# A change to a kernel

A Trainium2 kernel in raw Bass. Each change is traced through the code before it is run; then its result is given, and at the end why.

## The inputs

From the reference program:

~~~python
kernel_name = 'mk_adj_preln_d2_adj_128_95fbd6'
_drawn_inputs = setup_inputs
def setup_inputs(seed: int = 0):
    np.random.seed(seed)
    _w = jnp.asarray
    def _rec_inputs():
        import jax
        import jax.numpy as jnp
        _gk = jax.random.key(seed)
        x = -0.000929 + 1 * jax.random.normal(jax.random.fold_in(_gk, 1), (8192, 128), jnp.float32)
        _a = jax.random.bernoulli(jax.random.fold_in(_gk, 2), 0.00195312, (8192, 8192))
        _a = jnp.logical_or(_a, jnp.swapaxes(_a, -1, -2))
        _a = jnp.logical_or(_a, jnp.eye(8192, dtype=bool))
        adj = _a.astype(jnp.int32)
        return x, adj
    x, adj = _rec_inputs()
    def _L0_gnn_setup():
        import jax
        import jax.numpy as jnp
        import numpy as np
        from jax import lax
        N = 8192
        F = 128
        CHUNK = 64
        key = jax.random.key(seed)
        kx, ka = jax.random.split(key)
        X = jax.random.normal(kx, (N, F), dtype=jnp.float32)
        adj = jax.random.randint(ka, (N, N), 0, 2, dtype=jnp.int32)
        return {'X': X, 'adj': adj}
    _L0_gnn_all = _L0_gnn_setup()
    _L0_gnn_in = {k: v for k, v in _L0_gnn_all.items() if k in ()}
    del _L0_gnn_all
    def _L1_gnn_setup():
        import jax, jax.numpy as jnp
        import numpy as np
        NEG_INF = -9000000000000000.0
        ALPHA = 0.2
        key = jax.random.key(seed)
        k1, k2, k3, k4 = jax.random.split(key, 4)
        N, F_IN, H, D = (8192, 128, 4, 32)
        h = jax.random.normal(k1, (N, F_IN), dtype=jnp.float32)
        adj = jax.random.randint(k2, (N, N), 0, 2, dtype=jnp.int32)
        W = jax.random.normal(k3, (F_IN, H * D), dtype=jnp.float32) * (1.0 / np.sqrt(F_IN))
        a = jax.random.normal(k4, (1, H, 2 * D), dtype=jnp.float32)
        return {'h': h, 'adj': adj, 'W': W, 'a': a}
    _L1_gnn_all = _L1_gnn_setup()
    _L1_gnn_in = {k: v for k, v in _L1_gnn_all.items() if k in ('W', 'a', )}
    del _L1_gnn_all
    return {
        "x": x,
        "adj": adj,
        "L1_gnn_W": _L1_gnn_in["W"],
        "L1_gnn_a": _L1_gnn_in["a"],
    }
def setup_inputs(seed=0):
    import zlib
    import numpy as np
    out = dict(_drawn_inputs(seed))
    spreads = {}
    factors = {}
    for name, (base, spread) in spreads.items():
        noise = np.random.default_rng([zlib.crc32(name.encode()), seed]).standard_normal(out[name].shape)
        drawn = base * np.exp(spread * noise) if base else spread * noise
        out[name] = jnp.asarray(drawn.astype(out[name].dtype))
    for name, factor in factors.items():
        out[name] = (out[name] * factor).astype(out[name].dtype)
    return out
~~~

## The kernel

This version passes the check below. Parts that the changes do not touch are left out, as marked.

~~~python
from contextlib import ExitStack
import concourse.bass as bass
import concourse.mybir as mybir
NODES = 8192
FEAT = 128
HEADS = 4
HDIM = FEAT // HEADS
ROWS = 128
TILES = NODES // ROWS
CHUNK = 128
CHUNKS = NODES // CHUNK
SLOTS = 64
ROUNDS = SLOTS // 8
GROW = FEAT + HEADS
WINDOW = 8
PLACES = WINDOW * ROWS
LEAD = WINDOW + 1
COUNT, NODE, NODE1 = SLOTS, SLOTS + 1, SLOTS + 2
RECORD = SLOTS + 3
LEVELS = [*range(26, 46), 48, 52, 56, 60, 64]
DIGIT = 128
BLOCK = SLOTS
BLOCKS = NODES // BLOCK
EPS = 1e-5
SLOPE = 0.2
MASKED = 9.0e15
PAD_SCORE = -1.0e17
ALL = 16
def gnn_program(nc, x, adj, weight, attn, out):
    f32, bf16, i32, u32 = mybir.dt.float32, mybir.dt.bfloat16, mybir.dt.int32, mybir.dt.uint32
    ALU, ACT, AX = mybir.AluOpType, mybir.ActivationFunctionType, mybir.AxisListType
    node_table = nc.dram_tensor("node_table", (NODES + 1, FEAT), f32).ap()
    attn_table = nc.dram_tensor("attn_table", (NODES + 1, GROW), f32).ap()
    mid = nc.dram_tensor("mid", (NODES, FEAT), f32).ap()
    ctx = ExitStack()
    with ctx:
        def sb(name, shape, dt=f32):
            return ctx.enter_context(nc.sbuf_tensor(name, shape, dt))
        def ps(name, shape):
            return ctx.enter_context(nc.psum_tensor(name, shape, f32))
        def sem(name):
            return ctx.enter_context(nc.semaphore(name))
        adj_in = [sb(f"adj_in{b}", [ROWS, NODES], i32) for b in range(2)]
        keys = sb("keys", [ROWS, NODES], bf16)
        gath = [sb(f"gath{b}", [ROWS, SLOTS, GROW]) for b in range(2)]
        records = sb("records", [ROWS, TILES, RECORD], u32)
        stage = [sb(f"stage{s}", [ROWS, RECORD], u32) for s in range(4)]
        built = sb("built", [ROWS, WINDOW, RECORD])
        node_number = sb("node_number", [ROWS, TILES, 2])
        tie = sb("tie", [ROWS, WINDOW])
        sort_key = sb("sort_key", [ROWS, WINDOW])
        int_space = [sb(f"int_space{d}", [ROWS, max(CHUNKS * 8, WINDOW * RECORD)], u32) for d in range(2)]
        built_int, digit_int = (v[:, 0:WINDOW * RECORD].rearrange("p (k r) -> p k r", r=RECORD) for v in int_space)
        cand, cand_base = (v[:, 0:CHUNKS * 8].bitcast(f32).rearrange("p (c k) -> p c k", k=8) for v in int_space)
        digits = [sb(f"digits{d}", [ROWS, WINDOW, RECORD], bf16) for d in range(2)]
        place = sb("place", [ROWS, WINDOW])
        place_number = sb("place_number", [ROWS, PLACES], mybir.dt.int16)
        onehot = sb("onehot", [ROWS, WINDOW, PLACES], bf16)
        key_diag = onehot[:, 0:2, :].rearrange("p k n -> p (k n)").bitcast(f32).rearrange("p (k r) -> p k r", r=ROWS)
        column_number = sb("column_number", [ROWS, CHUNK], bf16)
        chunk_base = sb("chunk_base", [ROWS, CHUNKS])
        is_nb = sb("is_nb", [ROWS, SLOTS])
        square_sum = sb("square_sum", [ROWS, TILES])
        listed = sb("listed", [ROWS, TILES])
        x_t = [sb(f"x_t{b}", [ROWS, FEAT]) for b in range(2)]
        mid_t = [sb(f"mid_t{b}", [ROWS, FEAT]) for b in range(2)]
        row_t = [sb(f"row_t{b}", [ROWS, GROW]) for b in range(2)]
        src_score = sb("src_score", [ROWS, TILES, HEADS])
# ... lines 69 to 79 left out
        quarter = sb("quarter", [ROWS, 1])
        ones = sb("ones", [ROWS, ROWS])
        ident = sb("ident", [ROWS, ROWS])
        w_cat = sb("w_cat", [FEAT, FEAT + 2 * HEADS])
# ... lines 84 to 102 left out
        part_sum = sb("part_sum", [ROWS, HEADS])
        p_keys = ps("p_keys", [ROWS, PLACES])
        p_sorted = ps("p_sorted", [ROWS, WINDOW, ROWS])
        p_T = ps("p_T", [FEAT, ROWS])
        p_row = ps("p_row", [ROWS, FEAT + 2 * HEADS])
# ... lines 108 to 125 left out
        wT_done = sem("wT_done")
        wT_copied = sem("wT_copied")
        wa_done = sem("wa_done")
        w_ready = sem("w_ready")
        adj_loaded = [sem(f"adj_loaded{b}") for b in range(2)]
        cast_done = sem("cast_done")
        squares_done = sem("squares_done")
        keys_used = sem("keys_used")
        build_step = sem("build_step")
        diag_made = sem("diag_made")
        keys_spread = sem("keys_spread")
        onehots_made = sem("onehots_made")
        sorted_done = sem("sorted_done")
        records_made = sem("records_made")
        list_ready = sem("list_ready")
        dve_holds = sem("dve_holds")
        gathered = [sem(f"gathered{b}") for b in range(2)]
        buffers_free = sem("buffers_free")
        max_made = sem("max_made")
        pool_holds = sem("pool_holds")
        post_step = sem("post_step")
        tile_var = sem("tile_var")
        tile_std = sem("tile_std")
        shift_made = sem("shift_made")
        mid_made = sem("mid_made")
# ... lines 151 to 193 left out
        class Tile:
            def __init__(self, v, j):
                self.v, self.j = v, j
                self.number = WINDOW * v + j
                self.half = (WINDOW // 2) * v + j // 2
                self.b, self.s, self.k = j % 2, j % 4, j % WINDOW
                self.window = v + j // WINDOW
            def plus(self, d):
                return Tile(self.v, self.j + d)
        def tile_of(rows, t):
            return rows[bass.ds(t, 1), :, :].rearrange("o p f -> (o p) f")
        def column(tensor, t):
            return tensor[:, bass.ds(t, 1), :].rearrange("p o c -> p (o c)")
        def stepper(engine, semaphore):
            count = [0]
            engine.sem_clear(semaphore)
            def step(ins):
                count[0] += 1
                ins.then_inc(semaphore, 1)
                engine.wait_ge(semaphore, count[0])
            return step
        def steps(engine, body):
            for j in range(LEAD):
                body(Tile(0, j), None)
            turns = (TILES - 2 * WINDOW) // WINDOW
            with engine.Fori(0, turns) as v:
                for j in range(WINDOW):
                    body(Tile(v, j + LEAD), Tile(v, j))
            for j in range(turns * WINDOW, TILES):
                body(Tile(0, j + LEAD) if j + LEAD < TILES else None, Tile(0, j))
        def sorted_tiles(engine, body, per_turn=WINDOW):
            with engine.Fori(0, TILES // WINDOW - 1) as v:
                for j in range(WINDOW):
                    body(Tile(v, j))
            for j in range(TILES - WINDOW, TILES):
                body(Tile(0, j))
        def level_of(slot):
            return max([level for level in LEVELS if level <= slot], default=0)
        def by_level(engine, length, levels, body):
            if len(levels) == 1:
                body(levels[0])
                return
            mid_level = len(levels) // 2
            with engine.If(length <= levels[mid_level - 1]):
                by_level(engine, length, levels[:mid_level], body)
            with engine.Else():
                by_level(engine, length, levels[mid_level:], body)
        def longest(engine, s):
            return engine.value_load(stage[s][0:1, COUNT:COUNT + 1], min_val=0, max_val=SLOTS)
        @block.sync
        def _(sp):
            sp.sem_inc(squares_done, 2)
            def load_adj(n):
                sp.wait_ge(squares_done, n.number + 1)
                sp.dma_start(adj_in[n.b][:], tile_of(adj_rows, n.number)).then_inc(adj_loaded[n.b], ALL)
            load_adj(Tile(0, 0))
            sp.dma_start(all_x, x.rearrange("(t p) f -> p t f", p=ROWS)).then_inc(all_x_loaded, ALL)
            load_adj(Tile(0, 1))
            sp.dma_start(w_cat[:, 0:FEAT], weight).then_inc(weights_loaded, ALL)
            sp.wait_ge(a_zeroed, 1)
            for h in range(HEADS):
                for col, lo in ((h, HDIM), (HEADS + h, 0)):
                    sp.dma_start(a_blocks[h * HDIM:(h + 1) * HDIM, col:col + 1],
                                 attn[0, h, lo:lo + HDIM].unsqueeze(1)).then_inc(a_loaded, ALL)
            def turn(n, q):
                if n is not None and not (isinstance(n.v, int) and n.number + 2 >= TILES):
                    load_adj(n.plus(2))
                if q is None and n.number == 1:
                    sp.wait_ge(nodes_relued, TILES // 4)
                    sp.dma_start(node_table[1:NODES + 1, :].rearrange("(t p) f -> p t f", p=ROWS), all_x).then_inc(nodes_stored, ALL)
                if q is not None:
                    sp.wait_ge(mid_made, q.number + 1)
                    sp.dma_start(tile_of(mid_rows, q.number), mid_t[q.b][:]).then_inc(mid_stored[q.b], ALL)
            steps(sp, turn)
            for b in range(2):
                sp.wait_ge(mid_stored[b], ALL * (1 + TILES // 2))
            sp.wait_ge(verdict, 1)
            bad_rows = sp.value_load(bad_count[0:1, 0:1], min_val=0, max_val=ROWS)
            with sp.If(bad_rows == 0):
                sp.sem_inc(out_made, 2)
                def load_mid(q):
                    sp.wait_ge(out_made, q.number + 1)
                    sp.dma_start(mid_t[q.b][:], tile_of(mid_rows, q.number)).then_inc(mid_loaded[q.b], ALL)
                sorted_tiles(sp, load_mid)
            with sp.Else():
                def dense_blocks(t_all, rows_of, width):
                    with sp.Fori(0, BLOCKS // 2) as c2:
                        for b in range(2):
                            n = t_all * BLOCKS + 2 * c2 + b
                            sp.wait_ge(dense_free, n + 1)
                            src = rows_of[bass.ds(2 * c2 + b, 1), :, :].rearrange("o k f -> (o k) f")
                            sp.dma_start(gath[b][:, :, 0:width], src.unsqueeze(0).to_broadcast([ROWS, BLOCK, width])).then_inc(dense_loaded[b], ALL)
                for b in range(2):
# ... lines 287 to 303 left out
                    sp.wait_ge(out_made, t + 1)
                    sp.dma_start(tile_of(out_rows, t), out_t[0][:]).then_inc(dense_out_stored, ALL)
                sp.wait_ge(dense_out_stored, ALL * (1 + TILES))
        @block.gpsimd
        def _(pool):
            pool.memset(a_blocks[:], 0.0).then_inc(a_zeroed, 1)
            def numbers(tensor, pattern, base, step):
                pool.iota(tensor, pattern=pattern, base=base, channel_multiplier=step,
                          allow_small_or_imprecise_dtypes=True).then_inc(const_made, 1)
            numbers(column_number[:], [[1, CHUNK]], 1, 0)
            numbers(chunk_base[:], [[CHUNK, CHUNKS]], 0, 0)
            numbers(node_number[:], [[ROWS, TILES], [1, 2]], 0, 1)
            numbers(place_number[:], [[1, PLACES]], 0, 0)
            numbers(tie[:], [[ROWS, WINDOW]], 0, 1)
            pool.memset(ident[:], 0.0).then_inc(const_made, 1)
            pool.wait_ge(const_made, 6)
            pool.affine_select(out=ident[:], in_=ident[:], compare_op=ALU.not_equal, fill=1.0, base=0,
                               pattern=[[-1, ROWS]], channel_multiplier=1).then_inc(const_made, 1)
            pool.memset(eps_t[:], EPS).then_inc(const_made, 1)
            pool.memset(quarter[:], -0.25).then_inc(const_made, 1)
            pool.memset(ones[:], 1.0).then_inc(const_made, 1)
            pool.memset(pad_row[:, 0:FEAT], 0.0).then_inc(pad_made, 1)
            pool.memset(pad_row[:, FEAT:GROW], PAD_SCORE).then_inc(pad_made, 1)
            pool.wait_ge(pad_made, 2)
            pool.dma_start(node_table[0:1, :], pad_row[:, 0:FEAT]).then_inc(scattered[0], ALL)
# ... lines 329 to 332 left out
            def gather_row(dst, table, s, col, done):
                pool.indirect_dma_start(dst, None, table, bass.IndirectOffsetOnAxis(ap=stage[s][:, col:col + 1], axis=0)).then_inc(done, ALL)
            def gather(table, width, q, done):
                def slots_from(first):
# ... lines 337 to 355 left out
            def gather_max(q):
                pool.wait_ge(buffers_free, q.number + 1)
                pool.sem_inc(pool_holds, 1)
                pool.wait_ge(list_ready, q.number + 1)
                pool.sem_inc(pool_holds, 1)
                gather_row(x_t[q.b][:], x, q.s, NODE, gathered[q.b])
                gather(node_table, FEAT, q, gathered[q.b])
            def scatter_row(q):
                pool.wait_ge(row_made, q.number + 1)
                pool.sem_inc(pool_holds, 1)
                pool.indirect_dma_start(attn_table, bass.IndirectOffsetOnAxis(ap=stage[q.s][:, NODE1:NODE1 + 1], axis=0),
                                        row_t[q.b][:], None).then_inc(scattered[q.b], ALL)
            def turn(q):
                if not (isinstance(q.v, int) and q.number == TILES - 1):
                    gather_max(q.plus(1))
                scatter_row(q)
# ... lines 372 to 375 left out
            with pool.If(bad_rows == 0):
                for b in range(2):
                    pool.wait_ge(scattered[b], ALL * (1 + TILES // 2))
                def gather_attn(q):
                    pool.wait_ge(attn_buffers_free, q.number + 1)
                    pool.sem_inc(pool_holds, 1)
                    pool.wait_ge(stage_ready, q.number + 1)
                    pool.sem_inc(pool_holds, 1)
                    gather(attn_table, GROW, q, attn_gathered[q.b])
                def scatter_out(q):
                    pool.wait_ge(out_ready, q.number + 1)
                    pool.sem_inc(pool_holds, 1)
                    pool.indirect_dma_start(out, bass.IndirectOffsetOnAxis(ap=stage[q.s][:, NODE:NODE + 1], axis=0),
                                            out_t[q.b][:], None).then_inc(scattered[q.b], ALL)
                def attn_turn(q):
                    if not (isinstance(q.v, int) and q.number == TILES - 1):
                        gather_attn(q.plus(1))
                    scatter_out(q)
# ... lines 394 to 396 left out
                    pool.wait_ge(scattered[b], ALL * (1 + TILES))
            with pool.Else():
                pool.nop()
        @block.tensor
        def _(pe):
            pe.wait_ge(const_made, 10)
            pe.wait_ge(weights_loaded, ALL)
            nc.tensor.transpose(p_w[:], w_cat[:, 0:FEAT], ident[:]).then_inc(wT_done, 1)
            pe.wait_ge(wT_copied, 1)
            pe.wait_ge(a_loaded, ALL * 2 * HEADS)
            nc.tensor.matmul(p_a, w_T[:], a_blocks[:], start=True, stop=True).then_inc(wa_done, 1)
            pe.wait_ge(w_ready, 1)
            def sort_window(w):
                pe.wait_ge(diag_made, w + 1)
                diag = key_diag.rearrange("p k r -> p (k r)")
                for c in range(0, PLACES, 512):
                    last = nc.tensor.matmul(p_keys[:, c:c + 512], ones[:], diag[:, c:c + 512], start=True, stop=True)
                last.then_inc(keys_spread, 1)
                pe.wait_ge(records_made, w + 1)
                pe.wait_ge(onehots_made, w + 1)
                terms = [(k, d) for k in range(WINDOW) for d in range(2)]
                for q in range(WINDOW):
                    for k, d in terms:
                        last = nc.tensor.matmul(p_sorted[:, q, 0:RECORD], onehot[:, k, q * ROWS:(q + 1) * ROWS],
                                                digits[d][:, k, :], start=(k, d) == terms[0], stop=(k, d) == terms[-1])
                last.then_inc(sorted_done, 1)
            def project(s):
                pe.wait_ge(tile_normed, s + 1)
                nc.tensor.transpose(p_T[:], normed[:], ident[:]).then_inc(transposed, 1)
                pe.wait_ge(T_copied, s + 1)
                nc.tensor.matmul(p_row[:], normed_T[:], w_cat[:], start=True, stop=True).then_inc(projected, 1)
            def turn(n, q):
                if n is not None and n.k == WINDOW - 1:
                    sort_window(n.window)
                if q is not None:
                    project(q.number)
            steps(pe, turn)
            pe.wait_ge(bad_row_made, 1)
            nc.tensor.matmul(p_bad, bad_row[:], ones[:, 0:1], start=True, stop=True).then_inc(bad_summed, 1)
            pe.wait_ge(verdict, 1)
            bad_rows = pe.value_load(bad_count[0:1, 0:1], min_val=0, max_val=ROWS)
            with pe.If(bad_rows == 0):
                pe.nop()
            with pe.Else():
                with pe.Fori(0, TILES) as t:
                    project(t + TILES)
        @block.scalar
        def _(act):
            act.sem_inc(keys_used, 1)
            act.sem_inc(records_made, 1)
            act.wait_ge(const_made, 10)
            def over_tiles(body, done):
                with act.Fori(0, TILES // 4) as v:
                    for j in range(4):
                        last = body(4 * v + j)
                    last.then_inc(done, 1)
            def input_sums():
                act.wait_ge(all_x_loaded, ALL)
                over_tiles(lambda t: nc.scalar.activation(column(all_sq, t), column(all_x, t), ACT.Copy,
                                                          accum_out=sums[:, bass.ds(t, 1)]), sums_made)
            def input_variances():
                act.wait_ge(neg_mean_made, 1)
                over_tiles(lambda t: nc.scalar.activation(column(all_sq, t), column(all_x, t), ACT.Square, bias=neg_mean[:, bass.ds(t, 1)],
                                                          accum_out=var_sums[:, bass.ds(t, 1)]), var_made)
                act.wait_ge(var_made, TILES // 4)
                nc.scalar.activation(stat_r[:], var_sums[:], ACT.Sqrt, bias=eps_t[:], scale=1.0 / FEAT).then_inc(std_made, 1)
            def input_normed():
                act.wait_ge(shifts_made, 1)
                over_tiles(lambda t: nc.scalar.activation(column(all_x, t), column(all_x, t), ACT.Relu, bias=shifts[:, bass.ds(t, 1)],
                                                          scale=stat_r[:, bass.ds(t, 1)]), nodes_relued)
            def cast(n):
                act.wait_ge(adj_loaded[n.b], ALL * (n.half + 1))
                act.wait_ge(keys_used, n.number + 1)
                nc.scalar.activation(keys[:], adj_in[n.b][:], ACT.Copy).then_inc(cast_done, 1)
            def square(n):
                act.wait_ge(cast_done, n.number + 1)
                nc.scalar.activation(adj_in[n.b][:].bitcast(f32), adj_in[n.b][:], ACT.Square, bias=quarter[:],
                                     accum_out=square_sum[:, bass.ds(n.number, 1)]).then_inc(squares_done, 1)
            def norm_and_row(t, s, b, stored, value):
                act.wait_ge(tile_var, s + 1)
                nc.scalar.activation(std[:], mean_var[:, 1:2], ACT.Sqrt, bias=eps_t[:]).then_inc(tile_std, 1)
                act.wait_ge(shift_made, s + 1)
                nc.scalar.activation(normed[:], mid_t[b][:], ACT.Relu, bias=shift[:], scale=rstd[:]).then_inc(tile_normed, 1)
                act.wait_ge(transposed, s + 1)
                nc.scalar.activation(normed_T[:], p_T[:], ACT.Copy).then_inc(T_copied, 1)
                act.wait_ge(projected, s + 1)
                act.wait_ge(stored, value)
                nc.scalar.activation(row_t[b][:], p_row[:, 0:GROW], ACT.Copy)
                nc.scalar.activation(column(src_score, t), p_row[:, GROW:], ACT.Copy).then_inc(row_made, 1)
            def join_weights():
                act.wait_ge(wT_done, 1)
                nc.scalar.activation(w_T[:], p_w[:], ACT.Copy).then_inc(wT_copied, 1)
                act.wait_ge(wa_done, 1)
                act.wait_ge(weights_loaded, ALL)
                nc.scalar.activation(w_cat[:, FEAT:], p_a, ACT.Copy).then_inc(w_ready, 1)
            cast(Tile(0, 0))
            input_sums()
            square(Tile(0, 0))
            meanwhile = {0: input_variances, 1: input_normed, 2: join_weights}
            def turn(n, q):
                more = n is not None and not (isinstance(n.v, int) and n.number + 1 >= TILES)
                if more:
                    cast(n.plus(1))
                if q is None and n.number in meanwhile:
                    meanwhile[n.number]()
                if n is not None and n.k == WINDOW - 1:
                    act.wait_ge(sorted_done, n.window + 2)
                    nc.scalar.activation(records[:, bass.ds(n.window * WINDOW, WINDOW), :], p_sorted[:, :, 0:RECORD],
                                         ACT.Copy).then_inc(records_made, 1)
                if q is not None:
                    norm_and_row(q.number, q.number, q.b, scattered[q.b], ALL * (q.half + 1))
                if more:
                    square(n.plus(1))
            steps(act, turn)
            act.wait_ge(verdict, 1)
            bad_rows = act.value_load(bad_count[0:1, 0:1], min_val=0, max_val=ROWS)
            def elu_exp(t):
                act.wait_ge(neg_made, t + 1)
                nc.scalar.activation(neg_exp[:], neg[:], ACT.Exp).then_inc(neg_exped, 1)
            with act.If(bad_rows == 0):
                with act.Fori(0, TILES) as t:
                    act.wait_ge(score_made, t + 1)
                    nc.scalar.activation(prob[:], score[:], ACT.Exp).then_inc(prob_made, 1)
                    elu_exp(t)
            with act.Else():
                act.sem_inc(dense_row_stored, ALL)
                for b in range(2):
                    act.wait_ge(scattered[b], ALL * (1 + TILES // 2))
# ... lines 525 to 533 left out
        def _(dve):
            V = nc.vector
            dve.sem_inc(buffers_free, 2)
            dve.sem_inc(sorted_done, 1)
            for b in range(2):
                dve.sem_inc(mid_stored[b], ALL)
            step = stepper(dve, setup)
            step(V.memset(score[:], 0.0))
            dve.wait_ge(const_made, 10)
            def input_means():
                dve.wait_ge(sums_made, TILES // 4)
                V.tensor_scalar(neg_mean[:], sums[:], -1.0 / FEAT, None, ALU.mult).then_inc(neg_mean_made, 1)
            def input_shifts():
                step = stepper(dve, setup)
                dve.wait_ge(std_made, 1)
                step(V.reciprocal(stat_r[:], stat_r[:]))
                V.tensor_tensor(shifts[:], neg_mean[:], stat_r[:], ALU.mult).then_inc(shifts_made, 1)
            def build(n):
# ... lines 552 to 556 left out
                for c in range(CHUNKS):
                    last = V.max(cand[:, c, :], by_chunk[:, c, :])
                last.then_inc(keys_used, 1)
                dve.wait_ge(keys_used, n.number + 2)
                base_b = chunk_base[:].unsqueeze(2).to_broadcast([ROWS, CHUNKS, 8])
                step(V.scalar_tensor_tensor(cand_base, cand, 0.0, base_b, ALU.is_gt, ALU.mult))
                step(V.tensor_tensor(cand, cand, cand_base, ALU.add))
                flat = cand.rearrange("p c k -> p (c k)")
                for r in range(ROUNDS):
                    eight = built[:, n.k, 8 * r:8 * r + 8]
                    step(V.max(eight, flat))
                    if r < ROUNDS - 1:
                        step(V.match_replace(flat, eight, flat, 0.0))
                step(V.tensor_scalar(is_nb[:], built[:, n.k, 0:SLOTS], 0.0, 0.0, ALU.is_gt, ALU.add,
                                     accum_out=built[:, n.k, COUNT:COUNT + 1]))
            def rank_window(w):
                step = stepper(dve, build_step)
                first = w * WINDOW
                V.tensor_copy(listed[:, bass.ds(first, WINDOW)], built[:, :, COUNT])
                V.tensor_copy(built[:, :, NODE:NODE1 + 1], node_number[:, bass.ds(first, WINDOW), :])
                step(V.scalar_tensor_tensor(sort_key[:], built[:, :, COUNT], float(PLACES), tie[:], ALU.mult, ALU.add))
                dve.wait_ge(sorted_done, w + 1)
                V.tensor_tensor(key_diag, ident[:].unsqueeze(1).to_broadcast([ROWS, WINDOW, ROWS]),
                                sort_key[:].unsqueeze(2).to_broadcast([ROWS, WINDOW, ROWS]), ALU.mult).then_inc(diag_made, 1)
                dve.wait_ge(keys_spread, w + 1)
                for k in range(WINDOW):
                    last = V.tensor_scalar(onehot[:, k, :], p_keys[:], sort_key[:, k:k + 1], 0.0, ALU.is_gt, ALU.add,
                                           accum_out=place[:, k:k + 1])
                step(last)
                for k in range(WINDOW):
                    V.tensor_scalar(onehot[:, k, :], place_number[:], place[:, k:k + 1], None, ALU.is_equal)
                step(V.tensor_copy(built_int, built[:]))
                for d, bits in enumerate((NODES * 2 - DIGIT, DIGIT - 1)):
                    step(V.tensor_scalar(digit_int, built_int, bits, None, ALU.bitwise_and))
                    step(V.tensor_copy(digits[d][:], digit_int))
                dve.sem_inc(onehots_made, 1)
            def stage_record(q):
                dve.wait_ge(records_made, q.window + 2)
                if not (isinstance(q.v, int) and q.number < 4):
                    dve.wait_ge(scattered[q.b], ALL * q.half)
                V.tensor_copy(stage[q.s][:], column(records, q.number)).then_inc(list_ready, 1)
            def post(s, b, stored_before, step):
                dve.wait_ge(mid_stored[b], stored_before)
                V.tensor_tensor(mid_t[b][:], x_t[b][:], nb_max[:], ALU.add).then_inc(mid_made, 1)
                dve.wait_ge(mid_made, s + 1)
                step(V.bn_stats(bn[:], mid_t[b][:]))
                V.bn_aggr(mean_var[:], bn[:]).then_inc(tile_var, 1)
                dve.wait_ge(tile_std, s + 1)
                step(V.reciprocal(rstd[:], std[:]))
                V.scalar_tensor_tensor(shift[:], mean_var[:, 0:1], -1.0, rstd[:], ALU.mult, ALU.mult).then_inc(shift_made, 1)
# ... lines 607 to 609 left out
            def landed(b, done, dmas):
                dve.reg_add(expected[b], expected[b], ALL * dmas)
                dve.wait_ge(done, dve.snap(expected[b]))
                dve.sem_inc(dve_holds, 1)
            def maximum(q):
                step = stepper(dve, post_step)
                dve.wait_ge(list_ready, q.number + 1)
                dve.sem_inc(dve_holds, 1)
                length = longest(dve, q.s)
                def with_slots(slots):
                    landed(q.b, gathered[q.b], slots + 1)
                    V.tensor_reduce(nb_max[:], gath[q.b][:, 0:slots, 0:FEAT].rearrange("p k f -> p f k"),
                                    AX.X, ALU.max).then_inc(max_made, 1)
                by_level(dve, length, LEVELS, with_slots)
                dve.wait_ge(max_made, q.number + 1)
                post(q.number, q.b, ALL * (q.half + 1), step)
                dve.wait_ge(mid_made, q.number + 1)
                dve.sem_inc(buffers_free, 1)
            def turn(n, q):
                if n is not None:
                    build(n)
                    if n.k == WINDOW - 1:
                        rank_window(n.window)
                if q is None:
                    if n.number in (0, 1):
                        (input_means, input_shifts)[n.number]()
                    if n.number == WINDOW - 1:
                        for j in range(2):
                            stage_record(Tile(0, j))
                    return
                maximum(q)
                if not (isinstance(q.v, int) and q.number + 2 >= TILES):
                    stage_record(q.plus(2))
            steps(dve, turn)
            step = stepper(dve, check_step)
            dve.wait_ge(squares_done, TILES + 2)
            step(V.tensor_scalar(bad[:], listed[:], 0.5, NODES / 16, ALU.mult, ALU.add))
            step(V.tensor_tensor(bad[:], bad[:], square_sum[:], ALU.not_equal))
            step(V.tensor_scalar(empty[:], listed[:], 0.0, None, ALU.is_equal))
            step(V.tensor_tensor(bad[:], bad[:], empty[:], ALU.max))
            step(V.tensor_reduce(bad_row[:], bad[:], AX.X, ALU.max))
            dve.sem_inc(bad_row_made, 1)
            dve.wait_ge(bad_summed, 1)
            V.tensor_copy(bad_count[:], p_bad).then_inc(verdict, 1)
            dve.wait_ge(verdict, 1)
            bad_rows = dve.value_load(bad_count[0:1, 0:1], min_val=0, max_val=ROWS)
            def finish(t, b, step, stored, value):
                step(V.reciprocal(total[:], total[:]))
                agg_h = agg[:].rearrange("p (h d) -> p h d", h=HEADS)
                step(V.tensor_tensor(agg_h, agg_h, total[:].unsqueeze(2).to_broadcast([ROWS, HEADS, HDIM]), ALU.mult))
                V.tensor_scalar(neg[:], agg[:], 0.0, None, ALU.min).then_inc(neg_made, 1)
                step(V.scalar_tensor_tensor(pos[:], agg[:], 0.0, mid_t[b][:], ALU.max, ALU.add))
                dve.wait_ge(neg_exped, t + 1)
                dve.wait_ge(stored, value)
                return V.scalar_tensor_tensor(out_t[b][:], neg_exp[:], -1.0, pos[:], ALU.add, ALU.add)
            def scores(t, b, slots, step):
                dst = gath[b][:, 0:slots, FEAT:GROW].rearrange("p k h -> p h k")
                e = score[:, :, 0:slots]
                step(V.tensor_tensor(e, dst, column(src_score, t).unsqueeze(2).to_broadcast([ROWS, HEADS, slots]), ALU.add))
                step(V.scalar_tensor_tensor(e, e, SLOPE, e, ALU.mult, ALU.max))
            def weigh(b, slots, step, into):
                g = gath[b][:, 0:slots, 0:FEAT]
                w = prob[:, :, 0:slots].rearrange("p h k -> p k h").unsqueeze(3).to_broadcast([ROWS, slots, HEADS, HDIM])
                g_h = g.rearrange("p k (h d) -> p k h d", h=HEADS)
                step(V.tensor_tensor(g_h, g_h, w, ALU.mult))
                return V.tensor_reduce(into[:], g.rearrange("p k f -> p f k"), AX.X, ALU.add)
            with dve.If(bad_rows == 0):
                dve.sem_inc(attn_buffers_free, 2)
                for b in range(2):
                    dve.reg_mov(expected[b], 0)
                def stage_list(q):
                    dve.wait_ge(scattered[q.b], ALL * (TILES // 2 + q.half))
                    V.tensor_copy(stage[q.s][:], column(records, q.number)).then_inc(stage_ready, 1)
                def attend(q):
                    t, b = q.number, q.b
                    dve.wait_ge(stage_ready, t + 1)
                    dve.sem_inc(dve_holds, 1)
                    length = longest(dve, q.s)
                    def with_slots(slots):
                        step = stepper(dve, attn_step)
                        landed(b, attn_gathered[b], slots)
                        e = score[:, :, 0:slots]
                        scores(t, b, slots, step)
                        step(V.tensor_reduce(peak[:], e, AX.X, ALU.max))
                        V.tensor_tensor(e, e, peak[:].unsqueeze(2).to_broadcast([ROWS, HEADS, slots]), ALU.subtract).then_inc(score_made, 1)
                        dve.wait_ge(prob_made, t + 1)
                        V.tensor_reduce(total[:], prob[:, :, 0:slots], AX.X, ALU.add)
                        weigh(b, slots, step, agg).then_inc(agg_made, 1)
                    by_level(dve, length, LEVELS, with_slots)
                    dve.wait_ge(agg_made, t + 1)
                    dve.sem_inc(attn_buffers_free, 1)
                    step = stepper(dve, attn_step)
                    dve.wait_ge(mid_loaded[b], ALL * (q.half + 1))
                    finish(t, b, step, scattered[b], ALL * (1 + TILES // 2 + q.half)).then_inc(out_ready, 1)
                    dve.wait_ge(out_ready, t + 1)
                    dve.sem_inc(out_made, 1)
                for b in range(2):
                    dve.wait_ge(scattered[b], ALL * (1 + TILES // 2))
                for j in range(2):
                    stage_list(Tile(0, j))
                def attn_turn(q):
                    if not (isinstance(q.v, int) and q.number + 2 >= TILES):
                        stage_list(q.plus(2))
                    attend(q)
                sorted_tiles(dve, attn_turn)
            with dve.Else():
                mask = adj_in[0][:].bitcast(f32)
                dve.sem_inc(dense_free, 2)
                dve.sem_inc(dense_mask_free, 1)
                dve.sem_inc(dense_out_stored, ALL)
                with dve.Fori(0, TILES) as t:
                    step = stepper(dve, dense_step)
                    dve.wait_ge(dense_adj_loaded, ALL * (t + 1))
                    step(V.tensor_scalar(mask, adj_in[0][:], 0.0, None, ALU.not_equal))
                    step(V.memset(nb_max[:], 0.0))
                    with dve.Fori(0, BLOCKS // 2) as c2:
                        for b in range(2):
                            step = stepper(dve, dense_step)
                            dve.wait_ge(dense_loaded[b], ALL * (t * (BLOCKS // 2) + c2 + 1))
                            g = gath[b][:, :, 0:FEAT]
                            m = mask[:, bass.ds((2 * c2 + b) * BLOCK, BLOCK)].unsqueeze(2).to_broadcast([ROWS, BLOCK, FEAT])
                            step(V.tensor_tensor(g, g, m, ALU.mult))
                            step(V.tensor_reduce(part[:], g.rearrange("p k f -> p f k"), AX.X, ALU.max))
                            step(V.tensor_tensor(nb_max[:], nb_max[:], part[:], ALU.max))
                            dve.sem_inc(dense_free, 1)
                    step = stepper(dve, post_step)
                    dve.wait_ge(dense_x_loaded, ALL * (t + 1))
                    post(t + TILES, 0, ALL * (1 + TILES // 2 + t), step)
                    dve.sem_inc(dense_mask_free, 1)
                agg_h = agg[:].rearrange("p (h d) -> p h d", h=HEADS)
                with dve.Fori(0, TILES) as t:
# ... lines 741 to 774 left out
def kernel(x, adj, L1_gnn_W, L1_gnn_a):
    import numpy as np
    import concourse.bacc as bacc
    from concourse.bass_utils import run_bass_kernel_spmd
    arrays = {"x": np.asarray(x), "adj": np.asarray(adj), "weight": np.asarray(L1_gnn_W), "attn": np.asarray(L1_gnn_a)}
    nc = bacc.Bacc("TRN2", target_bir_lowering=False, num_devices=1)
    args = [nc.dram_tensor(n, a.shape, mybir.dt.from_np(a.dtype), kind="ExternalInput").ap() for n, a in arrays.items()]
    out = nc.dram_tensor("out", (NODES, FEAT), mybir.dt.float32, kind="ExternalOutput").ap()
    gnn_program(nc, *args, out)
    return run_bass_kernel_spmd(nc, [arrays], core_ids=[0]).results[0]["out"]
~~~

## The check

Each version is built for the chip and then run in the instruction-level simulator with its race detector on. The run must end, and the outputs must be finite and agree with the reference within bounds. A version can fail by a data race, a semaphore race, a deadlock, NaN or inf, wrong values, a read of memory that it has not written, or a refusal by the build. The simulator fills memory that was never written with NaN and refuses most reads of bytes that still belong to an earlier tile.

## Change 1, to the kernel above

~~~diff
--- before.py
+++ after.py
@@ -14,7 +14,7 @@
 GROW = FEAT + HEADS
 WINDOW = 8
 PLACES = WINDOW * ROWS
-LEAD = WINDOW + 1
+LEAD = WINDOW + 2
 COUNT, NODE, NODE1 = SLOTS, SLOTS + 1, SLOTS + 2
 RECORD = SLOTS + 3
 LEVELS = [*range(26, 46), 48, 52, 56, 60, 64]
@@ -53,7 +53,7 @@
         built_int, digit_int = (v[:, 0:WINDOW * RECORD].rearrange("p (k r) -> p k r", r=RECORD) for v in int_space)
         cand, cand_base = (v[:, 0:CHUNKS * 8].bitcast(f32).rearrange("p (c k) -> p c k", k=8) for v in int_space)
         digits = [sb(f"digits{d}", [ROWS, WINDOW, RECORD], bf16) for d in range(2)]
-        place = sb("place", [ROWS, WINDOW])
+        standing = sb("standing", [ROWS, WINDOW])
         place_number = sb("place_number", [ROWS, PLACES], mybir.dt.int16)
         onehot = sb("onehot", [ROWS, WINDOW, PLACES], bf16)
         key_diag = onehot[:, 0:2, :].rearrange("p k n -> p (k n)").bitcast(f32).rearrange("p (k r) -> p k r", r=ROWS)
@@ -135,6 +135,9 @@
         diag_made = sem("diag_made")
         keys_spread = sem("keys_spread")
         onehots_made = sem("onehots_made")
+        standing_made = sem("standing_made")
+        squares_made = sem("squares_made")
+        digits_made = sem("digits_made")
         sorted_done = sem("sorted_done")
         records_made = sem("records_made")
         list_ready = sem("list_ready")
@@ -258,7 +261,7 @@
             def turn(n, q):
                 if n is not None and not (isinstance(n.v, int) and n.number + 2 >= TILES):
                     load_adj(n.plus(2))
-                if q is None and n.number == 1:
+                if q is None and n.number == 5:
                     sp.wait_ge(nodes_relued, TILES // 4)
                     sp.dma_start(node_table[1:NODES + 1, :].rearrange("(t p) f -> p t f", p=ROWS), all_x).then_inc(nodes_stored, ALL)
                 if q is not None:
@@ -313,7 +316,7 @@
             numbers(column_number[:], [[1, CHUNK]], 1, 0)
             numbers(chunk_base[:], [[CHUNK, CHUNKS]], 0, 0)
             numbers(node_number[:], [[ROWS, TILES], [1, 2]], 0, 1)
-            numbers(place_number[:], [[1, PLACES]], 0, 0)
+            numbers(place_number[:], [[2, PLACES]], 1 - PLACES, 0)
             numbers(tie[:], [[ROWS, WINDOW]], 0, 1)
             pool.memset(ident[:], 0.0).then_inc(const_made, 1)
             pool.wait_ge(const_made, 6)
@@ -413,6 +416,7 @@
                     last = nc.tensor.matmul(p_keys[:, c:c + 512], ones[:], diag[:, c:c + 512], start=True, stop=True)
                 last.then_inc(keys_spread, 1)
                 pe.wait_ge(records_made, w + 1)
+                pe.wait_ge(digits_made, w + 1)
                 pe.wait_ge(onehots_made, w + 1)
                 terms = [(k, d) for k in range(WINDOW) for d in range(2)]
                 for q in range(WINDOW):
@@ -472,6 +476,22 @@
                 act.wait_ge(cast_done, n.number + 1)
                 nc.scalar.activation(adj_in[n.b][:].bitcast(f32), adj_in[n.b][:], ACT.Square, bias=quarter[:],
                                      accum_out=square_sum[:, bass.ds(n.number, 1)]).then_inc(squares_done, 1)
+            def sort_places(w):
+                act.wait_ge(keys_spread, w + 1)
+                for k in range(WINDOW):
+                    last = nc.scalar.activation(onehot[:, k, :], p_keys[:], ACT.Sign, scale=-1.0, bias=sort_key[:, k:k + 1],
+                                                accum_out=standing[:, k:k + 1])
+                last.then_inc(standing_made, 1)
+                act.wait_ge(standing_made, w + 1)
+                for k in range(WINDOW):
+                    last = nc.scalar.activation(onehot[:, k, :], place_number[:], ACT.Square, bias=standing[:, k:k + 1])
+                last.then_inc(squares_made, 1)
+                act.wait_ge(squares_made, w + 1)
+                nc.scalar.activation(onehot[:], onehot[:], ACT.Relu, scale=-1.0, bias=ones[:, 0:1]).then_inc(onehots_made, 1)
+            def take_records(w):
+                act.wait_ge(sorted_done, w + 2)
+                nc.scalar.activation(records[:, bass.ds(w * WINDOW, WINDOW), :], p_sorted[:, :, 0:RECORD],
+                                     ACT.Copy).then_inc(records_made, 1)
             def norm_and_row(t, s, b, stored, value):
                 act.wait_ge(tile_var, s + 1)
                 nc.scalar.activation(std[:], mean_var[:, 1:2], ACT.Sqrt, bias=eps_t[:]).then_inc(tile_std, 1)
@@ -490,23 +510,22 @@
                 act.wait_ge(weights_loaded, ALL)
                 nc.scalar.activation(w_cat[:, FEAT:], p_a, ACT.Copy).then_inc(w_ready, 1)
             cast(Tile(0, 0))
-            input_sums()
             square(Tile(0, 0))
-            meanwhile = {0: input_variances, 1: input_normed, 2: join_weights}
+            meanwhile = {0: input_sums, 2: input_variances, 4: input_normed, 6: join_weights}
             def turn(n, q):
                 more = n is not None and not (isinstance(n.v, int) and n.number + 1 >= TILES)
                 if more:
                     cast(n.plus(1))
                 if q is None and n.number in meanwhile:
                     meanwhile[n.number]()
-                if n is not None and n.k == WINDOW - 1:
-                    act.wait_ge(sorted_done, n.window + 2)
-                    nc.scalar.activation(records[:, bass.ds(n.window * WINDOW, WINDOW), :], p_sorted[:, :, 0:RECORD],
-                                         ACT.Copy).then_inc(records_made, 1)
                 if q is not None:
                     norm_and_row(q.number, q.number, q.b, scattered[q.b], ALL * (q.half + 1))
+                if n is not None and n.k == WINDOW - 1:
+                    sort_places(n.window)
                 if more:
                     square(n.plus(1))
+                if n is not None and n.k == WINDOW - 1:
+                    take_records(n.window)
             steps(act, turn)
             act.wait_ge(verdict, 1)
             bad_rows = act.value_load(bad_count[0:1, 0:1], min_val=0, max_val=ROWS)
@@ -578,18 +597,11 @@
                 dve.wait_ge(sorted_done, w + 1)
                 V.tensor_tensor(key_diag, ident[:].unsqueeze(1).to_broadcast([ROWS, WINDOW, ROWS]),
                                 sort_key[:].unsqueeze(2).to_broadcast([ROWS, WINDOW, ROWS]), ALU.mult).then_inc(diag_made, 1)
-                dve.wait_ge(keys_spread, w + 1)
-                for k in range(WINDOW):
-                    last = V.tensor_scalar(onehot[:, k, :], p_keys[:], sort_key[:, k:k + 1], 0.0, ALU.is_gt, ALU.add,
-                                           accum_out=place[:, k:k + 1])
-                step(last)
-                for k in range(WINDOW):
-                    V.tensor_scalar(onehot[:, k, :], place_number[:], place[:, k:k + 1], None, ALU.is_equal)
                 step(V.tensor_copy(built_int, built[:]))
                 for d, bits in enumerate((NODES * 2 - DIGIT, DIGIT - 1)):
                     step(V.tensor_scalar(digit_int, built_int, bits, None, ALU.bitwise_and))
                     step(V.tensor_copy(digits[d][:], digit_int))
-                dve.sem_inc(onehots_made, 1)
+                dve.sem_inc(digits_made, 1)
             def stage_record(q):
                 dve.wait_ge(records_made, q.window + 2)
                 if not (isinstance(q.v, int) and q.number < 4):
@@ -631,9 +643,11 @@
                     if n.k == WINDOW - 1:
                         rank_window(n.window)
                 if q is None:
-                    if n.number in (0, 1):
-                        (input_means, input_shifts)[n.number]()
-                    if n.number == WINDOW - 1:
+                    if n.number == 1:
+                        input_means()
+                    if n.number == 3:
+                        input_shifts()
+                    if n.number == WINDOW:
                         for j in range(2):
                             stage_record(Tile(0, j))
                     return
~~~

### Trace

1. Hunks in order.
   - `LEAD` goes from 9 to 10.
   - SBUF `place` is replaced by `standing`, same shape [128, 8] f32.
   - Three semaphores are added: `standing_made`, `squares_made`, `digits_made`.
   - SP: the store of `all_x` to `node_table` moves from prologue turn 1 to turn 5.
   - Pool: `place_number` becomes 2p - 1023, int16.
   - PE: `sort_window` gains `pe.wait_ge(digits_made, w + 1)`.
   - ACT: new `sort_places` (reads `p_keys`, `sort_key`, `place_number`, `ones`; writes `onehot`, `standing`) and `take_records`.
   - ACT: startup passes move to turns 0, 2, 4, 6. In `turn`, `norm_and_row` now precedes `sort_places`, and `take_records` ends the turn.
   - DVE: `rank_window` loses the wait on `keys_spread` and both onehot loops, and increments `digits_made` instead of `onehots_made`.
   - DVE: input means move to turn 1, shifts to turn 3, first staging to turn 8.

2. Trip counts with `LEAD` 10. The prologue runs n = 0..9. `turns` = (64-16)/8 = 6, so the loop runs q = 8v+j and n = 8v+j+10, ending at q = 47, n = 57. The tail runs q = 48..63 with n = 58..63 and then None. Every n appears once. The `b` of n is (j+10)%2 = j%2, which matches the parity of its number, and `half` is 4v+(j+10)//2. The indices are consistent. The window end `n.k == 7` falls at n = 7 (q None), then n = 15 with q = 5, n = 23 with q = 13, and so on.

3. Is the new arithmetic right? `Sign(sort_key - p_keys)` summed over 1024 keys gives (lower - greater) = 1023 - 2g for distinct keys, where g is the place. Adding 2p - 1023 gives 2(p-g), whose square is 0 on the match and at least 4 elsewhere. `Relu(1 - sq)` gives 1 or 0. The extremes of `place_number`, -1023 and 1023, fit int16, and bf16 rounding of the squares cannot bring a value of 4 or more below 1. ACT may read PSUM and SBUF, and the [P,1] biases are legal. The values hold.

4. Do the removed waits expose `onehot`? `key_diag` aliases `onehot[:, 0:2]`. ACT first writes after `act.wait_ge(keys_spread, w + 1)`, which follows PE's reads of the diagonal. DVE rewrites `key_diag` only after `dve.wait_ge(sorted_done, w + 1)`, when PE has finished reading the previous window's `onehot`. That wait comes before the `digits` writes too. Inside `sort_places`, `standing_made` and `squares_made` separate the three dependent passes. The buffer handover is closed.

5. `sort_key` is rewritten before the `sorted_done` wait. Can DVE overwrite it for window 1 while ACT still reads it for window 0? ACT runs `sort_places(0)` in turn 7 and `cast(9)` in turn 8, and DVE builds tile 9 only from that cast. The rewrite at n = 15 therefore lies behind window 0's ACT reads.

6. Prologue order.
   - ACT turn 0 does `cast(1)` and `input_sums`; DVE turn 1 does `input_means`.
   - ACT turn 2 does `cast(3)`, which needs `keys_used` 4, meaning builds 0..2 plus the initial 1; then it waits for `neg_mean_made`, already given in DVE turn 1.
   - DVE turn 3 waits for `std_made` from ACT turn 2, and ACT turn 4 waits for `shifts_made`.
   - SP turn 5 waits for `nodes_relued` from ACT turn 4.
   - No cycle appears here. The storage declarations of `all_x` and `all_sq` are left out, so any aliasing cannot be judged.

7. Window 0, turn 7, where q is None. DVE `rank_window(0)` increments `diag_made`, and PE spreads keys to give `keys_spread` 1. ACT has no `norm_and_row` in this turn, so it enters `sort_places(0)` and gives `onehots_made` 1. PE needs `records_made` 1 (the initial increment), `digits_made` 1 and `onehots_made` 1, all given. `sorted_done` becomes 2 with DVE's initial 1, `take_records(0)` passes, and `records_made` becomes 2. DVE's `stage_record` in turn 8 waits for exactly 2. The first window completes.

8. Turns q = 0..4 (n = 10..14) hold no window end. PE runs `project(0)` to `project(4)`, leaving `transposed` at 5. No printed line pre-increments that semaphore, and ACT waits for s+1 each time, in step with PE.

9. Turn n = 15, q = 5. Does the new ACT order agree with PE's? PE's `turn`, unchanged, reads `sort_window(n.window)` and then `project(q.number)`. In `sort_window(1)` PE waits for `diag_made` 2, which DVE gives from `rank_window(1)` before `maximum(5)`. PE spreads the keys, making `keys_spread` 2. `records_made` is 2 and DVE brings `digits_made` to 2. PE then stops at `pe.wait_ge(onehots_made, w + 1)`, needing 2 with the value at 1.

10. Who supplies the second `onehots_made`? DVE's `dve.sem_inc(onehots_made, 1)` is removed. The only printed producer is the last activation of `sort_places(1)` on ACT. In the same turn ACT first calls `norm_and_row(5, ...)`. Its early waits can be met: `maximum(5)` on DVE gives `tile_var` 6, ACT gives `tile_std` 6, DVE gives `shift_made` 6, and `normed` is written. The next line is `act.wait_ge(transposed, s + 1)`, a wait for 6.

11. `transposed` 6 comes only from the transpose in `project(5)`. In PE's program that stands behind all of `sort_window(1)`, including the unmet `onehots_made` wait. PE therefore waits for ACT's `sort_places(1)`, and ACT waits for PE's `project(5)`. Could queue behaviour escape this? The Trainium skill's TensorE page allows only weight loads to be pulled ahead of in-flight matmuls; matmuls stay in program order. A transpose is such a matmul, and it sits behind a sequencer wait. The cycle is closed on every schedule.

12. Was this cycle present before? Previously DVE made the onehots in `rank_window(1)`, ahead of `maximum(5)`, and ACT waited for `sorted_done` before `norm_and_row`, matching PE's sort-then-project order. Moving the onehots to ACT behind `norm_and_row`, with PE's order kept, creates the fault. `LEAD` does not avoid it, because every window end after the first pairs with a real q.

13. Weighing. The arithmetic, the `onehot` handover and the prologue show no fault in the printed lines, though `build`, `gather` and the aliases are partly left out. The certain fault is the PE/ACT cycle at n = 15, q = 5. DVE would next stop at `stage_record` of tile 8, wanting `records_made` 3, and the other engines would follow. The forecast is a deadlock in the first loop pass.

Verdict before the run: it deadlocks (chance of passing: 3 in 100).

### Result

The version deadlocked.

~~~text
DeadlockException: Deadlock detected!
simulate(): machine quiescent with 43 timeline(s) still parked — deadlock:
  core 0 I-13321: parked on SemWait { wait: SyncWait { sync_type: semaphore, id: 126, ant_name: Some("onehots_made"), wait_mode: sem_ge_reg, wait_value: None, wait_reg: Some("PE_tmp_13313") }, receive_overhead_ns: 29 }
~~~

## Trying a fix

Steps 9 to 11 found this. The parked wait, `onehots_made` through register `PE_tmp_13313`, is PE's in `sort_window`; the printed message is only one of 43 timelines. Swapping PE's two calls matches ACT's new order and keeps `norm_and_row` ahead of `sort_places`.

~~~diff
--- before.py
+++ after.py
@@ -431,8 +431,8 @@
                 nc.tensor.matmul(p_row[:], normed_T[:], w_cat[:], start=True, stop=True).then_inc(projected, 1)
             def turn(n, q):
+                if q is not None:
+                    project(q.number)
                 if n is not None and n.k == WINDOW - 1:
                     sort_window(n.window)
-                if q is not None:
-                    project(q.number)
             steps(pe, turn)
             pe.wait_ge(bad_row_made, 1)
~~~

At n = 15, `project(5)` needs only `maximum(5)` and ACT's `norm_and_row(5)`; DVE's `rank_window(1)` before it no longer waits for `keys_spread`. Then `sort_window(1)` meets `sort_places(1)`, and `records_made` reaches 3 before tile 8 is staged at q = 6. Buffers and counts stay as they were. A hidden fault could lie in left-out aliases of `all_x` or in the startup passes, but a pass is likely. Chance of passing: 85 in 100.

The patched version passed the check.

The run confirms that the reordered calls end without deadlock and within the check's bounds; the patched version was not run on a chip. The patch cures the fault. It gives up part of an overlap that change 1's order allowed: `sort_window(1)` now spreads its keys only after `project(5)`, so the spread can run beside only the last two copies of `norm_and_row(5)`. The aliases that the forecast left open raised no error, but no run tested any hunk alone.

## Why change 1 failed

Each engine meets the waits of its program in order, so two engines deadlock when each stops at a wait whose signal the other gives only after its own unmet wait. The opposite call orders of PE and ACT closed such a cycle. This comes from the code. Before the change, DVE's onehots needed no work from ACT in that turn, only PE's `keys_spread`, which PE gives before it waits for `onehots_made`. The Trainium skill's page on debugging hangs lists unsatisfiable semaphore waits as a cause, so a chip would hang too (not run).

The trace in hindsight. The forecast of a deadlock was right; steps 9 to 11 decided it.

Step 10 is loose in "ACT first calls `norm_and_row(5, ...)`": `cast(n.plus(1))`, tile 16, comes first, and its `keys_used` value of 17 is reached in `build(15)`.

Step 12 is false in "ahead of `maximum(5)`": before the change `LEAD` was 9, so n = 15 was paired with q = 6 and the onehots came ahead of `maximum(6)`. Its conclusion stands.

Step 13 is false in "DVE would next stop at `stage_record` of tile 8": `maximum(6)` precedes that call, and its `post` waits for `tile_std` 7, which the stuck ACT never gives.

The pass of the patched version agrees with the sort handover of steps 3 to 5 and the startup order of steps 6 and 7. The check found no fault in the `all_x` storage that step 6 left open.

To carry over. When work that feeds a semaphore moves to another engine, compare the call order of the engine that now signals with that of the engine that waits, within one loop turn that has both a new tile and an old one. A prologue turn without the old tile can complete and hide the cycle.
